# A change to a kernel

A Trainium2 kernel in Tile for eight cores. Each change is traced through the code before it is run; then its result is given, and at the end why.

## The inputs

From the reference program:

~~~python
kernel_name = 'mk_cond_seq_d1_seqx_r2_8215a7'
~~~

The reference program's inputs, by name, type and shape, before any split over the cores:

~~~text
x: bfloat16 [4, 1024, 512]
cond_1024: bfloat16 [4, 512]
L0_cond_g1: bfloat16 [1]
L0_cond_g2: bfloat16 [1]
L0_cond_gq: bfloat16 [1]
L0_cond_gk: bfloat16 [1]
L0_cond_Wqkv: bfloat16 [1536, 512]
L0_cond_bqkv: bfloat16 [1536]
L0_cond_Wproj: bfloat16 [512, 512]
L0_cond_bproj: bfloat16 [512]
L0_cond_Wfc1: bfloat16 [2048, 512]
L0_cond_bfc1: bfloat16 [2048]
L0_cond_Wfc2: bfloat16 [512, 2048]
L0_cond_bfc2: bfloat16 [512]
L0_cond_Wada: bfloat16 [3072, 512]
L0_cond_bada: bfloat16 [3072]
~~~

## The kernel

This version passes the check below.

~~~python
from contextlib import ExitStack
import concourse.bass as bass
import concourse.tile as tile
from concourse import mybir
from concourse.libnrt import (
    get_dma_mask_from_physical,
    logical_to_physical_core_id,
    PhysicalAddress,
)
from concourse.masks import make_identity
BF = mybir.dt.bfloat16
F32 = mybir.dt.float32
AF = mybir.ActivationFunctionType
ALU = mybir.AluOpType
I32 = mybir.dt.int32
ET = mybir.EngineType
D = 512
HD = 32
DM = 2048
T = 1024
CH = 256
NCH = 2
GROUPS = [list(range(8))]
def input_shard_spec() -> dict[str, tuple]:
    eight = ("core_a", "core_b", "hbm")
    return {"L0_cond_Wfc1": (eight, None), "L0_cond_Wfc2": (None, eight)}
def _bits(mask):
    return bin(mask).count("1")
def kernel(tc: tile.TileContext, ins: dict, outs: list) -> None:
    nc = tc.nc
    out = outs[0]
    x = ins["x"]
    cond = ins["cond_1024"]
    W = {k[len("L0_cond_"):]: v for k, v in ins.items() if k.startswith("L0_cond_")}
    pid = nc.partition_id()
    hh = pid % 2
    bb = pid // 2
    consts = tc.sbuf_pool(name="consts", bufs=1)
    sb = tc.sbuf_pool(name="sb", bufs=2)
    ps_sc = tc.psum_pool(name="ps_sc", bufs=2)
    ps_av = tc.psum_pool(name="ps_av", bufs=1)
    ps_m = tc.psum_pool(name="ps_m", bufs=2)
    with consts as cp, sb as sp, ps_sc as psc, ps_av as pav, ps_m as pm, nc.allow_low_precision(
        reason="bf16 storage"
    ):
        out_own = cp.tile([128, 4, D], BF, name="out_own")
        out_all = cp.tile([128, 8, 4, D], BF, name="out_all")
        w1T = cp.tile([128, 8, 4, 256], BF, name="w1T")
        w2T = cp.tile([128, 8, 2, D], BF, name="w2T")
        o_recv = [cp.tile([128, 2, CH], BF, name=f"o_recv{c}") for c in range(NCH)]
        o_send = [cp.tile([128, 2, CH], BF, name=f"o_send{c}") for c in range(NCH)]
        _body(tc, nc, locals())
def _body(tc, nc, env):
    g = dict(env)
    (cp, sp, psc, pav, pm) = (g["cp"], g["sp"], g["psc"], g["pav"], g["pm"])
    x, cond, W, out = g["x"], g["cond"], g["W"], g["out"]
    pid, hh, bb = g["pid"], g["hh"], g["bb"]
    w1T, w2T, o_recv, o_send, out_own, out_all = (
        g["w1T"], g["w2T"], g["o_recv"], g["o_send"], g["out_own"], g["out_all"])
    stack = ExitStack()
    stack2 = ExitStack()
    stack2.enter_context(tc.manual_schedule(engines={ET.PE, ET.Activation}))
    cc = stack.enter_context(tc.collective(
        replica_groups=GROUPS, shared_outs=[w1T[:], w2T[:]] + [t[:] for t in o_recv],
        sems=2 + NCH))
    w_sem, ex_sem = cc.sems[:2], cc.sems[2:2 + NCH]
    warm = cp.tile([128, 8], F32, name="warm")
    nc.vector.memset(warm[:], 0.0)
    nc.scalar.activation(warm[:], warm[:], AF.Tanh)
    c_r = cp.tile([4, 128], BF, name="c_r")
    nc.sync.dma_start(
        out=c_r[:], in_=cond[bass.ds(bb, 1), :].rearrange("o (t p) -> (o t) p", p=128))
    c_b = cp.tile([128, D], BF, name="c_b")
    vec = cp.tile([128, 128], BF, name="vec")
    nc.vector.memset(vec[:], 0.0)
    gsc = cp.tile([1, 3], BF, name="gsc")
    vecA = cp.tile([24, 128], BF, name="vecA")
    nc.scalar.dma_start(out=vecA[:], in_=W["bada"].rearrange("(t p) -> t p", p=128))
    g1_b = cp.tile([128, 1], BF, name="g1_b")
    nc.scalar.dma_start(
        out=g1_b[:], in_=W["g1"].rearrange("(o a) -> o a", o=1).broadcast_to([128, 1]))
    xv = x.rearrange("b (h t) d -> (b h) t d", h=2)
    xn = [cp.tile([128, 4, D], BF, name=f"xn{i}") for i in range(2)]
    for i in range(2):
        nc.sync.dma_start(
            out=xn[0][:, 2 * i:2 * i + 2, :],
            in_=xv[bass.ds(pid, 1), 256 * i:256 * i + 256].rearrange("o (n p) d -> p (o n) d", p=128))
        if i == 0:
            nc.sync.dma_start(out=c_b[:], in_=cond[bass.ds(bb, 1), :].broadcast_to([128, D]))
    wada = [cp.tile([128, 8, D], BF, name="wada0"), cp.tile([128, 16, D], BF, name="wada1")]
    wadv = W["Wada"].rearrange("(t p) d -> p t d", p=128)
    nc.scalar.dma_start(out=wada[0][:, 4:8, :], in_=wadv[:, 4:8, :])
    nc.sync.dma_start(out=wada[0][:, 0:4, :], in_=wadv[:, 0:4, :])
    nc.sync.dma_start(
        out=xn[1][:],
        in_=xv[bass.ds(bb * 2 + 1 - hh, 1)].rearrange("o (n p) d -> p (o n) d", p=128))
    wq = cp.tile([128, 6, D], BF, name="wq")
    wqv = W["Wqkv"].rearrange("(s h t p) d -> s h p t d", s=3, h=2, p=128)
    R_BQ, R_BPROJ, R_B1, R_B2 = 40, 44, 48, 64
    rowsv = lambda a: a.rearrange("(t p) -> t p", p=128)
    bqv = W["bqkv"].rearrange("(s h t p) -> s h t p", s=3, h=2, p=128)
    ident = cp.tile([128, 128], BF, name="ident")
    make_identity(nc, ident[:])
    for i, k in enumerate(("gq", "gk", "g2")):
        nc.gpsimd.dma_start(out=gsc[0:1, i:i + 1], in_=W[k].rearrange("(o a) -> o a", o=1))
    for s in range(2):
        nc.gpsimd.dma_start(
            out=vec[R_BQ + 2 * s:R_BQ + 2 * s + 2, :],
            in_=bqv[s][bass.ds(hh, 1)].rearrange("o t p -> (o t) p"))
    for s in (1, 0, 2):
        nc.sync.dma_start(
            out=wq[:, 2 * s:2 * s + 2, :],
            in_=wqv[s][bass.ds(hh, 1)].rearrange("o p t d -> p (o t) d"))
    bv_b = cp.tile([128, 256], BF, name="bv_b")
    nc.gpsimd.dma_start(
        out=bv_b[:],
        in_=bqv[2][bass.ds(hh, 1)].rearrange("o t p -> o (t p)").broadcast_to([128, 256]))
    nc.gpsimd.dma_start(out=vec[R_BPROJ:R_BPROJ + 4, :], in_=rowsv(W["bproj"]))
    nc.gpsimd.dma_start(out=vec[R_B1:R_B1 + 16, :], in_=rowsv(W["bfc1"]))
    nc.gpsimd.dma_start(out=vec[R_B2:R_B2 + 4, :], in_=rowsv(W["bfc2"]))
    w1n = cp.tile([128, 2, D], BF, name="w1n")
    w2n = cp.tile([128, 4, 256], BF, name="w2n")
    nc.sync.dma_start(out=w1n[:], in_=W["Wfc1"].rearrange("(t p) d -> p t d", p=128))
    nc.sync.dma_start(out=w2n[:], in_=W["Wfc2"].rearrange("(t p) f -> p t f", p=128))
    for i in range(4):
        nc.sync.dma_start(
            out=wada[1][:, 4 * i:4 * i + 4, :], in_=wadv[:, 8 + 4 * i:12 + 4 * i, :])
    wpn = cp.tile([128, 4, D], BF, name="wpn")
    wpv = W["Wproj"].rearrange("(t p) (h i) -> h p t i", p=128, h=2)
    nc.sync.dma_start(
        out=wpn[:, :, 0:256], in_=wpv[bass.ds(hh, 1)].rearrange("o p t i -> p (o t) i"))
    nc.sync.dma_start(
        out=wpn[:, :, 256:512], in_=wpv[bass.ds(1 - hh, 1)].rearrange("o p t i -> p (o t) i"))
    ones = cp.tile([128, 128], BF, name="ones")
    nc.vector.memset(ones[:], 1.0)
    blk = cp.tile([128, 4], BF, name="blk")
    nc.vector.memset(blk[:], 0.0)
    for r in range(4):
        nc.vector.memset(blk[32 * r:32 * r + 32, r:r + 1], 1.0)
    mhalf = cp.tile([128, 64], F32, name="mhalf")
    nc.vector.memset(mhalf[:], -0.5)
    wz = cp.tile([128, 512], BF, name="wz")
    nc.vector.memset(wz[:], 0.0)
    wps = pav.tile([128, 512], F32, name="wps", tag="po")
    for i in range(9):
        nc.tensor.matmul(wps[:], wz[:, 0:128], wz[:], start=True, stop=True)
    def big_ps(name, shape, dt):
        return psc.tile(shape, dt, name=name, tag="sc")
    def mis_ps(name, shape, dt):
        return pm.tile(shape, dt, name=name, tag="m")
    pc = mis_ps("pc", [128, 4], BF)
    nc.tensor.transpose(pc[:], c_r[:], ident[0:4, 0:4])
    cT = cp.tile([128, 4], F32, name="cT")
    nc.vector.tensor_copy(cT[:], pc[:])
    thT = cp.tile([128, 4], F32, name="thT")
    nc.scalar.activation(thT[:], cT[:], AF.Tanh, scale=0.5)
    nc.vector.tensor_scalar(thT[:], thT[:], 0.5, 0.5, ALU.mult, ALU.add)
    silT = cp.tile([128, 4], BF, name="silT")
    nc.vector.tensor_tensor(silT[:], thT[:], cT[:], ALU.mult)
    sil = cp.tile([128, D], F32, name="sil")
    nc.scalar.activation(sil[:], c_b[:], AF.Tanh, scale=0.5)
    nc.scalar.preload_act_table(AF.Sqrt)
    ada = cp.tile([128, 24], F32, name="ada")
    wadT = cp.tile([128, 2, 4, 512], BF, name="wadT", tag="hT")
    pada = pav.tile([128, 8], F32, name="pada", tag="psu")
    for hf in (1, 0):
        for d2 in range(2):
            pt = mis_ps("pt_wa", [128, 2, 512], BF)
            for e in range(2):
                for t in range(4):
                    dt = 2 * d2 + e
                    nc.tensor.transpose(
                        pt[:, e, t * 128:t * 128 + 128],
                        wada[0][:, 4 * hf + t, dt * 128:dt * 128 + 128], ident[:])
            nc.vector.tensor_copy(wadT[:, hf, 2 * d2:2 * d2 + 2, :], pt[:])
        for t in range(4):
            for dt in range(4):
                nc.tensor.matmul(
                    pada[:, 4 * hf + t:4 * hf + t + 1], wadT[:, hf, dt, t * 128:t * 128 + 128],
                    silT[:, dt:dt + 1], start=dt == 0, stop=dt == 3)
    def ada_rows(js):
        for j in js:
            jk = sp.tile([128, D], BF, name="jk")
            nc.vector.scalar_tensor_tensor(
                jk[:], wada[1][:, j - 8, :], 1.0, sil[:], ALU.mult, ALU.mult,
                accum_out=ada[:, j:j + 1])
    ssx = cp.tile([128, 8], F32, name="ssx")
    rsx = cp.tile([128, 8], F32, name="rsx")
    dg = cp.tile([128, 8, 128], BF, name="dg")
    for h in range(2):
        sl = slice(4 * h, 4 * h + 4)
        for i in range(4 * h, 4 * h + 4):
            junk = sp.tile([128, D], BF, name="junk")
            xi = xn[i // 4][:, i % 4, :]
            if i % 4 >= 2:
                nc.vector.scalar_tensor_tensor(
                    junk[:], xi, 1.0, xi, ALU.mult, ALU.mult, accum_out=ssx[:, i:i + 1])
            else:
                nc.scalar.activation(junk[:], xi, AF.Square, accum_out=ssx[:, i:i + 1])
        nc.scalar.activation(rsx[:, sl], ssx[:, sl], AF.Sqrt)
        nc.vector.tensor_scalar(rsx[:, sl], rsx[:, sl], 1e-12, None, ALU.max)
        nc.vector.reciprocal(rsx[:, sl], rsx[:, sl])
        for i in range(4 * h, 4 * h + 4):
            nc.vector.tensor_scalar(dg[:, i, :], ident[:], rsx[:, i:i + 1], None, ALU.mult)
    pva = mis_ps("pva", [128, 24], BF)
    nc.tensor.transpose(pva[:], vecA[:], ident[0:24, 0:24])
    bada = cp.tile([128, 24], F32, name="bada")
    nc.vector.tensor_copy(bada[:], pva[:])
    rD = float(D) ** 0.5
    sc1 = cp.tile([128, 4], F32, name="sc1")
    sc2 = cp.tile([128, 4], F32, name="sc2")
    def scales(s_t, off, g_):
        nc.vector.tensor_scalar(s_t[:], ada[:, off:off + 4], 1.0, rD, ALU.add, ALU.mult)
        nc.vector.tensor_scalar(s_t[:], s_t[:], g_, None, ALU.mult)
    nc.vector.tensor_tensor(ada[:, 0:8], pada[:], bada[:, 0:8], ALU.add)
    g1f = cp.tile([128, 1], F32, name="g1f")
    nc.vector.tensor_copy(g1f[:], g1_b[:])
    scales(sc1, 4, g1f[:])
    sh1 = ada[:, 0:4]
    wps = big_ps("wps2", [128, 512], F32)
    for i in range(6):
        nc.tensor.matmul(wps[:], wz[:, 0:128], wz[:], start=True, stop=True)
    wqT = cp.tile([128, 4, 768], BF, name="wqT")
    for dt in range(4):
        pt = mis_ps("pt_wq", [128, 768], BF)
        for j in (2, 3, 0, 1, 4, 5):
            nc.tensor.transpose(
                pt[:, 128 * j:128 * j + 128], wq[:, j, dt * 128:dt * 128 + 128], ident[:])
        if dt % 2 == 0:
            nc.vector.tensor_copy(wqT[:, dt, :], pt[:])
        else:
            nc.scalar.copy(wqT[:, dt, :], pt[:])
    hT = cp.tile([128, 4, T], BF, name="hT", tag="hT")
    for h in range(2):
        for d2 in range(2):
            if h == 0:
                pt = big_ps("pt_h", [128, 2, 512], F32)
                pts_ = [pt[:, 0], pt[:, 1]]
            elif d2 == 0:
                pts_ = [pav.tile([128, 512], F32, name="pt_h2", tag=t_)[:] for t_ in ("po", "psu")]
            else:
                pts_ = [mis_ps("pt_h3", [128, 512], F32)[:] for _ in range(2)]
            for e in range(2):
                dt = 2 * d2 + e
                for i in range(4):
                    nc.tensor.matmul(
                        pts_[e][:, i * 128:i * 128 + 128], xn[h][:, i, dt * 128:dt * 128 + 128],
                        dg[:, 4 * h + i, :], start=True, stop=True)
                if dt % 2 == 0:
                    nc.vector.tensor_scalar(
                        hT[:, dt, h * 512:h * 512 + 512], pts_[e], sc1[:, dt:dt + 1],
                        sh1[:, dt:dt + 1], ALU.mult, ALU.add)
                else:
                    nc.scalar.activation(
                        hT[:, dt, h * 512:h * 512 + 512], pts_[e], AF.Identity,
                        bias=sh1[:, dt:dt + 1], scale=sc1[:, dt:dt + 1])
    pv = mis_ps("pv", [128, 128], BF)
    nc.tensor.transpose(pv[:], vec[:], ident[:])
    vT = cp.tile([128, 128], F32, name="vT")
    nc.vector.tensor_copy(vT[:], pv[:])
    pg = mis_ps("pg", [128, 3], F32)
    nc.tensor.matmul(pg[:], ones[0:1, :], gsc[0:1, :], start=True, stop=True)
    gS = cp.tile([128, 3], F32, name="gS")
    nc.vector.tensor_copy(gS[:], pg[:])
    c_k = cp.tile([128, 1], F32, name="c_k")
    nc.vector.tensor_scalar(
        c_k[:], gS[:, 0:1], gS[:, 1:2], float(HD) ** 0.5, ALU.mult, ALU.mult)
    qkT = {}
    raw = {}
    sqs = {}
    pool_ins = []
    rnbs = {}
    v_sb = cp.tile([128, 8, 256], BF, name="v_sb")
    def rsqrt(dst, src, w):
        t = sp.tile([128, 64], F32, name="nt")[:, 0:w]
        nc.vector.tensor_scalar(
            t.bitcast(I32), src.bitcast(I32), 1, None, ALU.logical_shift_right)
        nc.vector.tensor_scalar(
            dst.bitcast(I32), t.bitcast(I32), -1, 0x5F3759DF, ALU.mult, ALU.add)
        for _ in range(3):
            nc.vector.tensor_tensor(t, dst, dst, ALU.mult)
            nc.vector.scalar_tensor_tensor(t, t, -0.5, src, ALU.mult, ALU.mult)
            nc.vector.scalar_tensor_tensor(dst, t, 1.5, dst, ALU.add, ALU.mult)
    def qk_mm(gr, s, h, mk):
        if h == 0:
            raw[s, gr] = cp.tile([128, T], BF, name=f"raw{s}{gr}", tag=f"raw{s}")
        pq = mk("pq", [128, 512], F32)
        for dt in range(4):
            nc.tensor.matmul(
                pq[:], wqT[:, dt, 256 * s + 128 * gr:256 * s + 128 * gr + 128],
                hT[:, dt, h * 512:h * 512 + 512], start=dt == 0, stop=dt == 3)
        bcol = vT[:, R_BQ + 2 * s + gr:R_BQ + 2 * s + gr + 1]
        sq = sp.tile([128, 512], BF, name="sq", bufs=4)
        rsl = raw[s, gr][:, h * 512:h * 512 + 512]
        if gr == 0:
            nc.scalar.activation(sq[:], pq[:], AF.Square, bias=bcol)
        nc.vector.tensor_scalar(rsl, pq[:], bcol, None, ALU.add)
        if gr == 1:
            pool_ins.append(nc.gpsimd.tensor_tensor(sq[:], rsl, rsl, ALU.mult))
        sqs[s, gr, h] = sq
    def qk_ss(gr):
        pss = mis_ps("pss", [128, 2, 8, 4], F32)
        for s in (1, 0):
            for i in range(8):
                nc.tensor.matmul(
                    pss[:, s, i, :], sqs[s, gr, i // 4][:, (i % 4) * 128:(i % 4) * 128 + 128],
                    blk[:], start=True, stop=True)
        ssq = cp.tile([128, 64], F32, name="ssq", tag="ssq")
        rn = cp.tile([128, 64], F32, name="rn", tag="rn")
        pssf = pss[:].rearrange("p s a b -> p (s a b)")
        if gr == 0:
            nc.scalar.activation(rn[:], pssf, AF.Sqrt)
            nc.vector.tensor_scalar(rn[:], rn[:], 1e-12, None, ALU.max)
            nc.vector.reciprocal(rn[:], rn[:])
        else:
            nc.vector.tensor_scalar(ssq[:], pssf, 1e-24, None, ALU.max)
            rsqrt(rn[:], ssq[:], 64)
        rnb = cp.tile([128, 2, 8, 4, HD], BF, name=f"rnb{gr}", tag="rnb")
        for s in (1, 0):
            dst = rnb[:, s].rearrange("p a b e -> p (a b) e")
            src = rn[:, 32 * s:32 * s + 32].unsqueeze(2).broadcast_to([128, 32, HD])
            if gr == 0 and s == 0:
                nc.scalar.copy(dst, src)
            else:
                nc.vector.tensor_copy(dst, src)
        rnbs[gr] = rnb
        for s in (0, 1):
            qkT[s, gr] = cp.tile([128, T], BF, name=f"qkT{s}{gr}")
    def qk_norm(gr, s, part, mk):
        tiles = [4 * part + i for i in range(4)] if s == 1 else [
            2 * part, 2 * part + 1, 4 + 2 * part, 5 + 2 * part]
        pb = mk("pb", [128, 2, 256], F32)
        for i, t in enumerate(tiles):
            nc.tensor.matmul(
                pb[:, i // 2, (i % 2) * 128:(i % 2) * 128 + 128],
                rnbs[gr][:, s, t].rearrange("p a e -> p (a e)"), ident[:], start=True, stop=True)
        view = lambda a: (
            a[:, part * 512:part * 512 + 512].rearrange("p (s t) -> p s t", s=2) if s == 1 else
            a[:].rearrange("p (s t) -> p s t", s=2)[:, :, part * CH:(part + 1) * CH])
        rsl, osl = view(raw[s, gr]), view(qkT[s, gr])
        if s == 1:
            return nc.vector.scalar_tensor_tensor(osl, rsl, c_k[:], pb[:], ALU.mult, ALU.mult)
        return nc.vector.tensor_tensor(osl, rsl, pb[:], ALU.mult)
    def v_part(i):
        pvv = mis_ps("pvv", [128, 2, 256], F32)
        for u in range(2):
            kt = 2 * i + u
            for dt in range(4):
                nc.tensor.matmul(
                    pvv[:, u, :], hT[:, dt, kt * 128:kt * 128 + 128], wqT[:, dt, 512:768],
                    start=dt == 0, stop=dt == 3 and i > 0)
            if i < 1:
                nc.tensor.matmul(
                    pvv[:, u, :], ones[0:1, :], bv_b[0:1, :], start=False, stop=True)
        if i < 1:
            nc.scalar.copy(v_sb[:, 2 * i:2 * i + 2, :], pvv[:])
        else:
            nc.vector.tensor_tensor(
                v_sb[:, 2 * i:2 * i + 2, :], pvv[:],
                bv_b[:].unsqueeze(1).broadcast_to([128, 2, 256]), ALU.add)
    incs = []
    def share(i):
        pt = mis_ps("pt_ws", [128, 1024], BF)
        for e in range(8):
            src = (w1n[:, e % 2, (e // 2) * 128:(e // 2) * 128 + 128] if i == 0 else
                   w2n[:, e % 4, (e // 4) * 128:(e // 4) * 128 + 128])
            nc.tensor.transpose(pt[:, e * 128:e * 128 + 128], src, ident[:])
        ws = cp.tile([128, 1024], BF, name=f"ws{i}")
        ins_ = nc.vector.tensor_copy(ws[:], pt[:])
        dst = (w1T, w2T)[i]
        incs.append(cc.remote_dma_broadcast_einops(
            dst[:].rearrange("p r a b -> p r (a b)"), ws[:],
            remote_sem=w_sem[i], repeat="R p f -> S p R f"))
        return ins_
    pts = {}
    acc = {}
    oos = {}
    def scores(n):
        c, gr, kt = n // 16, n // 8 % 2, n % 8
        qT = qkT[0, gr][:].rearrange("p (s t) -> p s t", s=2)[:, :, c * CH:(c + 1) * CH]
        kT = qkT[1, gr]
        scs = []
        for u in range(2):
            sc = big_ps("sc", [128, 2, 2, CH], F32)
            for w in range(2):
                r = 2 * u + w
                nc.tensor.matmul(
                    sc[:, w], kT[32 * r:32 * r + 32, kt * 128:kt * 128 + 128],
                    qT[32 * r:32 * r + 32], start=True, stop=True)
            scs.append(sc)
        return scs
    def av(n):
        c, gr, kt = n // 16, n // 8 % 2, n % 8
        if kt == 0:
            acc[0] = pav.tile([128, 2, CH], F32, name="po")
            acc[1] = pav.tile([128, 2, CH], F32, name="psu")
        po, psu = acc[0], acc[1]
        for r in range(4):
            nc.tensor.matmul(
                po[32 * r:32 * r + 32], v_sb[:, kt, gr * 128 + 32 * r:gr * 128 + 32 * r + 32],
                pts[n, r // 2][:, r % 2], start=kt == 0, stop=kt == 7,
                tile_position=(0, 32 * r))
        for r in range(4):
            nc.tensor.matmul(
                psu[32 * r:32 * r + 32], ones[:, 0:32],
                pts[n, r // 2][:, r % 2], start=kt == 0, stop=kt == 7,
                tile_position=(0, 32 * r))
        if kt == 7:
            rs = sp.tile([128, 2, CH], F32, name="rs")
            nc.scalar.activation(rs[:], psu[:], AF.Ln)
            nc.scalar.activation(rs[:], rs[:], AF.Exp, scale=-1.0)
            nc.vector.tensor_tensor(o_send[c][:, gr, :], po[:, 1, :], rs[:, 1, :], ALU.mult)
            oo = cp.tile([128, CH], BF, name=f"oo{c}{gr}")
            nc.vector.tensor_tensor(oo[:], po[:, 0, :], rs[:, 0, :], ALU.mult)
            oos[c, gr] = oo
    def step(n):
        if n < 32:
            scs = scores(n)
            for u in range(2):
                pts[n, u] = sp.tile([128, 2, 2, CH], BF, name="pt", bufs=6)
            nc.scalar.activation(pts[n, 0][:], scs[0][:], AF.Exp)
        if n > 0:
            av(n - 1)
        if n < 32:
            nc.scalar.activation(pts[n, 1][:], scs[1][:], AF.Exp)
    def send(c):
        for arm in tc.SwitchCoreId([mybir.EngineType.Pool], n=128):
            pa_ = PhysicalAddress.from_phys(int(arm) ^ 1)
            mask = get_dma_mask_from_physical(int(arm), int(arm) ^ 1)
            cc.remote_dma(
                o_recv[c][:], o_send[c][:], remote_sem=ex_sem[c], pid=pa_.pnc,
                routing_id=pa_.rid, dma_engine_mask=mask)
    def recv(c):
        cc.wait_inc(ex_sem[c], 16, acquire=[o_recv[c][:]])
    gb1 = cp.tile([128, 4], F32, name="gb1")
    gb2 = cp.tile([128, 4], F32, name="gb2")
    gm2b = cp.tile([128, D], F32, name="gm2b")
    sh2 = ada[:, 12:16]
    gm1 = ada[:, 8:12]
    gm2 = ada[:, 20:24]
    def ada_bias(a, b):
        nc.vector.tensor_tensor(ada[:, a:b], ada[:, a:b], bada[:, a:b], ALU.add)
    def late_ada():
        ada_bias(12, 24)
        scales(sc2, 16, gS[:, 2:3])
        nc.vector.tensor_tensor(gb2[:], gm2, vT[:, R_B2:R_B2 + 4], ALU.mult)
        gmb = cp.tile([128, 4], BF, name="gmb")
        nc.vector.tensor_copy(gmb[:], gm2)
        pb = mis_ps("pgm", [128, D], F32)
        for t in range(4):
            nc.tensor.matmul(
                pb[:, t * 128:t * 128 + 128], gmb[:, t:t + 1].broadcast_to([128, 128]), ident[:],
                start=True, stop=True)
        nc.vector.tensor_copy(gm2b[:], pb[:])
    wpT = cp.tile([128, 4, D], BF, name="wpT", tag="wq")
    xTb = cp.tile([128, 4, 512], BF, name="xTb", tag="xn1")
    def wp_part(it):
        pt = mis_ps("pt_wp", [128, 2, 512], BF)
        for e in range(2):
            for o in range(4):
                nc.tensor.transpose(
                    pt[:, e, o * 128:o * 128 + 128],
                    wpn[:, o, (2 * it + e) * 128:(2 * it + e) * 128 + 128], ident[:])
        return nc.vector.tensor_copy(wpT[:, 2 * it:2 * it + 2, :], pt[:])
    def x_part(dt):
        pt = mis_ps("pt_x", [128, 512], BF)
        for i in range(4):
            nc.tensor.transpose(
                pt[:, i * 128:i * 128 + 128], xn[0][:, i, dt * 128:dt * 128 + 128], ident[:])
        return nc.vector.tensor_copy(xTb[:, dt, :], pt[:])
    x2s, xss, sqs2, gls, us, rbs, rn2b = {}, {}, {}, {}, {}, {}, {}
    b1x = cp.tile([128, 16], F32, name="b1x")
    def shift_bias():
        sh2b = cp.tile([128, 4], BF, name="sh2b")
        nc.vector.tensor_copy(sh2b[:], sh2)
        pb = mis_ps("pb1", [128, 16], F32)
        for f in range(16):
            for dt in range(4):
                nc.tensor.matmul(
                    pb[:, f:f + 1], w1T[:, f // 2, dt, (f % 2) * 128:(f % 2) * 128 + 128],
                    sh2b[:, dt:dt + 1], start=dt == 0, stop=dt == 3)
        nc.vector.tensor_tensor(b1x[:], pb[:], vT[:, R_B1:R_B1 + 16], ALU.add)
    def proj_mm(c, o, pp, i):
        rhs = [oos[c, 0][:], oos[c, 1][:], o_recv[c][:, 0, :], o_recv[c][:, 1, :]]
        nc.tensor.matmul(
            pp, wpT[:, i, o * 128:o * 128 + 128], rhs[i], start=i == 0, stop=i == 3)
    def proj_out(c, o, pp):
        if o == 0:
            x2s[c] = cp.tile([128, 4, CH], BF, name=f"x2{c}")
            sqs2[c] = cp.tile([128, 4, CH], BF, name=f"sq2{c}", tag="sq2")
            xss[c] = cp.tile([128, 4, CH], BF, name=f"xs{c}", tag="xs")
        x2 = x2s[c]
        nc.vector.scalar_tensor_tensor(
            x2[:, o, :], pp, gm1[:, o:o + 1], xTb[:, o, c * CH:c * CH + CH],
            ALU.mult, ALU.add)
        nc.vector.tensor_scalar(xss[c][:, o, :], x2[:, o, :], sc2[:, o:o + 1], None, ALU.mult)
        eng = nc.gpsimd if c == 0 else nc.vector
        eng.tensor_tensor(sqs2[c][:, o, :], x2[:, o, :], x2[:, o, :], ALU.mult)
    def proj(c, o):
        pp = mis_ps("pp", [128, CH], F32)
        for i in range(4):
            proj_mm(c, o, pp[:], i)
        proj_out(c, o, pp[:])
    def norm2a(c):
        p2 = mis_ps("p2", [128, 2], F32)
        for i in range(2):
            for dt in range(4):
                nc.tensor.matmul(
                    p2[:, i:i + 1], sqs2[c][:, dt, i * 128:i * 128 + 128], ones[:, 0:1],
                    start=dt == 0, stop=dt == 3)
        ss2 = cp.tile([128, 2], F32, name=f"ss2{c}")
        nc.vector.tensor_scalar(ss2[:], p2[:], 1e-24, None, ALU.max)
        rn2 = cp.tile([128, 2], F32, name=f"rn2{c}")
        nc.gpsimd.tensor_tensor(rn2[:], ss2[:], mhalf[:, 0:2], ALU.pow)
        rn2b[c] = cp.tile([128, 2], BF, name=f"rn2b{c}")
        nc.vector.tensor_copy(rn2b[c][:], rn2[:])
    def norm2b(c):
        x2 = x2s[c]
        pb2 = mis_ps("pb2", [128, CH], F32)
        for i in range(2):
            nc.tensor.matmul(
                pb2[:, i * 128:i * 128 + 128], rn2b[c][:, i:i + 1].broadcast_to([128, 128]),
                ident[:], start=True, stop=True)
        rbs[c] = cp.tile([128, CH], F32, name=f"rb{c}", tag="rb")
        nc.vector.tensor_copy(rbs[c][:], pb2[:])
        for dt in range(4):
            nc.gpsimd.tensor_scalar(x2[:, dt, :], x2[:, dt, :], gb2[:, dt:dt + 1], None, ALU.add)
    def fc1_mm(c, f2, pfs):
        for e in range(2):
            f = 2 * f2 + e
            for dt in range(4):
                nc.tensor.matmul(
                    pfs[e], w1T[:, f // 2, dt, (f % 2) * 128:(f % 2) * 128 + 128],
                    xss[c][:, dt, :], start=dt == 0, stop=dt == 3)
    def rb_bc(c):
        return rbs[c][:].unsqueeze(1).broadcast_to([128, 2, CH])
    def gelu(c, f, src):
        nc.scalar.activation(gls[c][:, f, :], src, AF.Gelu_apprx_tanh, bias=b1x[:, f:f + 1])
    def fc1_0(f2):
        if f2 == 0:
            ugl = cp.tile([128, 2, 16, CH], BF, name="ugl0", tag="wada1")
            us[0], gls[0] = ugl[:, 0], ugl[:, 1]
        pf = mis_ps("pf", [128, 2, CH], F32)
        fc1_mm(0, f2, [pf[:, 0], pf[:, 1]])
        nc.vector.tensor_tensor(us[0][:, 2 * f2:2 * f2 + 2, :], pf[:], rb_bc(0), ALU.mult)
    def fc2(c, i, n0, n1):
        w = n1 - n0
        px = mis_ps("px", [128, w], BF)
        for dt in range(n0 // 128, n1 // 128):
            nc.tensor.transpose(
                px[:, dt * 128 - n0:dt * 128 - n0 + 128], x2s[c][:, dt, i * 128:i * 128 + 128],
                ident[:])
        pz = big_ps("pz", [128, w], F32)
        for f in range(16):
            nc.tensor.matmul(
                pz[:], gls[c][:, f, i * 128:i * 128 + 128], w2T[:, f // 2, f % 2, n0:n1],
                start=f == 0, stop=f == 15)
        zg = sp.tile([128, w], F32, name="zg", tag="zg")
        nc.vector.tensor_tensor(zg[:], pz[:], gm2b[:, n0:n1], ALU.mult)
        nc.vector.tensor_tensor(out_own[:, 2 * c + i, n0:n1], zg[:], px[:], ALU.add)
    outv = out.rearrange("b (h n p) d -> p (b h) n d", h=2, p=128)
    def gather(k, t0, nt, n0, n1, cc):
        out_sem = cc.sems
        sl = slice(t0, t0 + nt)
        cs = slice(n0, n1)
        for arm in tc.SwitchCoreId([mybir.EngineType.Pool], n=512):
            rank = arm.logical % 8
            me = int(arm) % 128
            dst = logical_to_physical_core_id(arm.logical - rank, arm.node_id_4)
            if rank:
                pa_ = PhysicalAddress.from_phys(dst, node_id=arm.node_id_4)
                cc.remote_dma(
                    out_all[:, rank, sl, cs], out_own[:, sl, cs], remote_sem=out_sem[k],
                    pid=pa_.pnc, routing_id=pa_.rid,
                    dma_engine_mask=get_dma_mask_from_physical(me, dst))
            else:
                n = sum(
                    _bits(get_dma_mask_from_physical(
                        logical_to_physical_core_id(arm.logical + r, arm.node_id_4), me))
                    for r in range(1, 8))
                cc.wait_inc(out_sem[k], n, acquire=[out_all[:]])
        nc.sync.dma_start(out=outv[:, 0, sl, cs], in_=out_own[:, sl, cs])
        for t in range(t0, t0 + nt):
            for i in range(2):
                rr = slice(1 + 4 * i, 5 + 3 * i)
                eng = nc.sync if k == 0 else (nc.sync, nc.scalar)[i]
                eng.dma_start(out=outv[:, rr, t, cs], in_=out_all[:, rr, t, cs])
    def memsets():
        with tc.issue_after(pool_ins[-1].ins):
            for r in range(1, 8):
                nc.gpsimd.memset(out_all[:, r], 0.0)
    def rows(after, js):
        with tc.issue_after(after.ins):
            ada_rows(js)
    def norms1():
        for a, b in ((1, 0), (0, 0), (1, 1), (0, 1)):
            last = qk_norm(1, a, b, mis_ps)
        memsets()
        with tc.issue_after(last.ins):
            nc.vector.tensor_scalar(sil[:], sil[:], 0.5, 0.5, ALU.mult, ALU.add)
            nc.vector.tensor_tensor(sil[:], sil[:], c_b[:], ALU.mult)
    def late_gate():
        ada_bias(8, 12)
        nc.vector.tensor_tensor(gb1[:], gm1, vT[:, R_BPROJ:R_BPROJ + 4], ALU.mult)
        for dt in range(4):
            nc.gpsimd.tensor_scalar(xTb[:, dt, :], xTb[:, dt, :], gb1[:, dt:dt + 1], None, ALU.add)
    sched = {
        0: [lambda: v_part(1)],
        1: [lambda: qk_mm(1, 1, 0, mis_ps)],
        2: [lambda: qk_mm(1, 1, 1, mis_ps)],
        3: [lambda: qk_mm(1, 0, 0, mis_ps)],
        4: [lambda: qk_mm(1, 0, 1, mis_ps), lambda: v_part(2)],
        5: [lambda: qk_ss(1)],
        6: [lambda: v_part(3)],
        7: [norms1],
        8: [lambda: rows(share(0), (8, 9))],
        9: [lambda: rows(share(1), (10, 11))],
        10: [lambda: rows(wp_part(0), (12, 13))],
        11: [lambda: rows(wp_part(1), (14, 15))],
        12: [lambda: rows(x_part(0), (16, 17))],
        13: [lambda: rows(x_part(1), (18, 19))],
        14: [lambda: rows(x_part(2), (20, 21))],
        15: [lambda: rows(x_part(3), (22, 23))],
        16: [late_gate, late_ada],
        19: [shift_bias],
        20: [lambda: proj(0, 0), lambda: proj(0, 1)],
        21: [lambda: proj(0, 2), lambda: proj(0, 3)],
        22: [lambda: norm2a(0)],
        23: [lambda: norm2b(0)],
    }
    for f2 in range(8):
        sched[24 + f2] = [lambda f2=f2: fc1_0(f2)]
    def steps(a, b):
        for n in range(a, b):
            step(n)
            for fn in sched.get(n, []):
                fn()
    for s_ in (1, 0):
        for h in range(2):
            qk_mm(0, s_, h, (big_ps, mis_ps)[h])
    qk_ss(0)
    nc.scalar.preload_act_table_set("natural_log_exp_and_others")
    v_part(0)
    qk_norm(0, 1, 0, big_ps)
    qk_norm(0, 0, 0, big_ps)
    qk_norm(0, 1, 1, mis_ps)
    qk_norm(0, 0, 1, mis_ps)
    steps(0, 18)
    send(0)
    recv(0)
    for i, t in enumerate((w1T, w2T)):
        cc.wait_inc(w_sem[i], incs[i], acquire=[t[:]])
    steps(18, 33)
    send(1)
    pps = [big_ps("pp1", [128, 2, 512], F32) for _ in range(2)]
    ppo = [pps[o // 2][:, o % 2, 0:CH] for o in range(4)]
    for o in range(4):
        for i in range(2):
            proj_mm(1, o, ppo[o], i)
    recv(1)
    for o in range(4):
        for i in range(2, 4):
            proj_mm(1, o, ppo[o], i)
        proj_out(1, o, ppo[o])
    for f in range(16):
        gelu(0, f, us[0][:, f, :])
    fc2(0, 0, 0, D)
    norm2a(1)
    fc2(0, 1, 0, D)
    norm2b(1)
    stack.close()
    cc2s = ExitStack()
    cc2 = cc2s.enter_context(tc.collective(
        replica_groups=GROUPS, shared_outs=[out_all[:]], sems=4))
    cc2.wait_entry_barrier(synchronizes=[out_all[:]])
    gather(0, 0, 2, 0, D, cc2)
    gls[1] = cp.tile([128, 16, CH], BF, name="gl1", tag="wada0")[:]
    u1 = {}
    def fc1_1(f2):
        pf = big_ps("pf1", [128, 2, CH], F32)
        fc1_mm(1, f2, [pf[:, 0], pf[:, 1]])
        u1[f2] = (pf, sp.tile([128, 2, CH], BF, name="u1", tag="pt", bufs=6))
    def fc1_1b(f2):
        pf, u = u1[f2]
        nc.vector.tensor_tensor(u[:], pf[:], rb_bc(1), ALU.mult)
        for e in range(2):
            gelu(1, 2 * f2 + e, u[:, e, :])
    for f2 in range(8):
        fc1_1(f2)
        fc1_1b(f2)
    fc2(1, 0, 0, D)
    gather(1, 2, 1, 0, D, cc2)
    fc2(1, 1, 0, 256)
    gather(2, 3, 1, 0, 256, cc2)
    fc2(1, 1, 256, D)
    gather(3, 3, 1, 256, D, cc2)
    cc2s.close()
    stack2.close()
~~~

## The check

Each version is built for the chip and then run in the instruction-level simulator with its race detector on. The run must end, and the outputs must be finite and agree with the reference within bounds. A version can fail by a data race, a semaphore race, a deadlock, NaN or inf, wrong values, a read of memory that it has not written, or a refusal by the build. The simulator fills memory that was never written with NaN and refuses most reads of bytes that still belong to an earlier tile. Tile gives a tile its slot at its first write; tiles of one tag take their slots in the order in which the code first writes them, while other ready work may be reordered; a deadlock over slots is found when the kernel is built.

## Change 1, to the kernel above

~~~diff
--- before.py
+++ after.py
@@ -173,6 +173,8 @@
                         pt[:, e, t * 128:t * 128 + 128],
                         wada[0][:, 4 * hf + t, dt * 128:dt * 128 + 128], ident[:])
             nc.vector.tensor_copy(wadT[:, hf, 2 * d2:2 * d2 + 2, :], pt[:])
+        for _ in range(4 if hf else 3):
+            nc.tensor.matmul(wps[:], wz[:, 0:128], wz[:], start=True, stop=True)
         for t in range(4):
             for dt in range(4):
                 nc.tensor.matmul(
@@ -217,21 +219,22 @@
     nc.vector.tensor_copy(g1f[:], g1_b[:])
     scales(sc1, 4, g1f[:])
     sh1 = ada[:, 0:4]
-    wps = big_ps("wps2", [128, 512], F32)
-    for i in range(6):
-        nc.tensor.matmul(wps[:], wz[:, 0:128], wz[:], start=True, stop=True)
     wqT = cp.tile([128, 4, 768], BF, name="wqT")
-    for dt in range(4):
-        pt = mis_ps("pt_wq", [128, 768], BF)
-        for j in (2, 3, 0, 1, 4, 5):
-            nc.tensor.transpose(
-                pt[:, 128 * j:128 * j + 128], wq[:, j, dt * 128:dt * 128 + 128], ident[:])
-        if dt % 2 == 0:
-            nc.vector.tensor_copy(wqT[:, dt, :], pt[:])
+    def wq_part(d2, js):
+        w = 128 * len(js)
+        pt = mis_ps("pt_wq", [128, 2, w], BF)
+        for e in range(2):
+            for u, j in enumerate(js):
+                nc.tensor.transpose(
+                    pt[:, e, 128 * u:128 * u + 128],
+                    wq[:, j, (2 * d2 + e) * 128:(2 * d2 + e) * 128 + 128], ident[:])
+        dst = wqT[:, 2 * d2:2 * d2 + 2, 128 * js[0]:128 * js[0] + w]
+        if d2 == 0:
+            nc.vector.tensor_copy(dst, pt[:])
         else:
-            nc.scalar.copy(wqT[:, dt, :], pt[:])
+            nc.scalar.copy(dst, pt[:])
     hT = cp.tile([128, 4, T], BF, name="hT", tag="hT")
-    for h in range(2):
+    def h_part(h):
         for d2 in range(2):
             if h == 0:
                 pt = big_ps("pt_h", [128, 2, 512], F32)
@@ -254,6 +257,10 @@
                     nc.scalar.activation(
                         hT[:, dt, h * 512:h * 512 + 512], pts_[e], AF.Identity,
                         bias=sh1[:, dt:dt + 1], scale=sc1[:, dt:dt + 1])
+    h_part(0)
+    for d2 in range(2):
+        wq_part(d2, (0, 1, 2, 3))
+    h_part(1)
     pv = mis_ps("pv", [128, 128], BF)
     nc.tensor.transpose(pv[:], vec[:], ident[:])
     vT = cp.tile([128, 128], F32, name="vT")
@@ -470,16 +477,17 @@
         return nc.vector.tensor_copy(xTb[:, dt, :], pt[:])
     x2s, xss, sqs2, gls, us, rbs, rn2b = {}, {}, {}, {}, {}, {}, {}
     b1x = cp.tile([128, 16], F32, name="b1x")
-    def shift_bias():
-        sh2b = cp.tile([128, 4], BF, name="sh2b")
+    def shift_bias(h):
+        sh2b = cp.tile([128, 4], BF, name=f"sh2b{h}")
         nc.vector.tensor_copy(sh2b[:], sh2)
-        pb = mis_ps("pb1", [128, 16], F32)
-        for f in range(16):
+        pb = mis_ps("pb1", [128, 8], F32)
+        for f in range(8 * h, 8 * h + 8):
             for dt in range(4):
                 nc.tensor.matmul(
-                    pb[:, f:f + 1], w1T[:, f // 2, dt, (f % 2) * 128:(f % 2) * 128 + 128],
+                    pb[:, f % 8:f % 8 + 1], w1T[:, f // 2, dt, (f % 2) * 128:(f % 2) * 128 + 128],
                     sh2b[:, dt:dt + 1], start=dt == 0, stop=dt == 3)
-        nc.vector.tensor_tensor(b1x[:], pb[:], vT[:, R_B1:R_B1 + 16], ALU.add)
+        nc.vector.tensor_tensor(
+            b1x[:, 8 * h:8 * h + 8], pb[:], vT[:, R_B1 + 8 * h:R_B1 + 8 * h + 8], ALU.add)
     def proj_mm(c, o, pp, i):
         rhs = [oos[c, 0][:], oos[c, 1][:], o_recv[c][:, 0, :], o_recv[c][:, 1, :]]
         nc.tensor.matmul(
@@ -559,7 +567,7 @@
         nc.vector.tensor_tensor(zg[:], pz[:], gm2b[:, n0:n1], ALU.mult)
         nc.vector.tensor_tensor(out_own[:, 2 * c + i, n0:n1], zg[:], px[:], ALU.add)
     outv = out.rearrange("b (h n p) d -> p (b h) n d", h=2, p=128)
-    def gather(k, t0, nt, n0, n1, cc):
+    def gather(k, t0, nt, n0, n1, cc, own=None):
         out_sem = cc.sems
         sl = slice(t0, t0 + nt)
         cs = slice(n0, n1)
@@ -579,57 +587,57 @@
                         logical_to_physical_core_id(arm.logical + r, arm.node_id_4), me))
                     for r in range(1, 8))
                 cc.wait_inc(out_sem[k], n, acquire=[out_all[:]])
-        nc.sync.dma_start(out=outv[:, 0, sl, cs], in_=out_own[:, sl, cs])
-        for t in range(t0, t0 + nt):
-            for i in range(2):
-                rr = slice(1 + 4 * i, 5 + 3 * i)
-                eng = nc.sync if k == 0 else (nc.sync, nc.scalar)[i]
-                eng.dma_start(out=outv[:, rr, t, cs], in_=out_all[:, rr, t, cs])
-    def memsets():
-        with tc.issue_after(pool_ins[-1].ins):
-            for r in range(1, 8):
-                nc.gpsimd.memset(out_all[:, r], 0.0)
+        with tc.If(pid == 0):
+            if own is not None:
+                a, b = own
+                nc.scalar.dma_start(out=outv[:, 0, a:b, :], in_=out_own[:, a:b, :])
+            for t in range(t0, t0 + nt):
+                nc.sync.dma_start(out=outv[:, 1:8, t, cs], in_=out_all[:, 1:8, t, cs])
     def rows(after, js):
         with tc.issue_after(after.ins):
             ada_rows(js)
-    def norms1():
-        for a, b in ((1, 0), (0, 0), (1, 1), (0, 1)):
-            last = qk_norm(1, a, b, mis_ps)
-        memsets()
+    def sil_late():
+        last = qk_norm(1, 1, 1, mis_ps)
         with tc.issue_after(last.ins):
             nc.vector.tensor_scalar(sil[:], sil[:], 0.5, 0.5, ALU.mult, ALU.add)
             nc.vector.tensor_tensor(sil[:], sil[:], c_b[:], ALU.mult)
+    def idle_mm():
+        w_ = mis_ps("wi", [128, 512], F32)
+        nc.tensor.matmul(w_[:], wz[:, 0:128], wz[:], start=True, stop=True)
     def late_gate():
         ada_bias(8, 12)
         nc.vector.tensor_tensor(gb1[:], gm1, vT[:, R_BPROJ:R_BPROJ + 4], ALU.mult)
         for dt in range(4):
             nc.gpsimd.tensor_scalar(xTb[:, dt, :], xTb[:, dt, :], gb1[:, dt:dt + 1], None, ALU.add)
     sched = {
-        0: [lambda: v_part(1)],
+        0: [lambda: v_part(1), lambda: qk_norm(0, 1, 1, mis_ps)],
         1: [lambda: qk_mm(1, 1, 0, mis_ps)],
         2: [lambda: qk_mm(1, 1, 1, mis_ps)],
         3: [lambda: qk_mm(1, 0, 0, mis_ps)],
         4: [lambda: qk_mm(1, 0, 1, mis_ps), lambda: v_part(2)],
         5: [lambda: qk_ss(1)],
         6: [lambda: v_part(3)],
-        7: [norms1],
-        8: [lambda: rows(share(0), (8, 9))],
-        9: [lambda: rows(share(1), (10, 11))],
-        10: [lambda: rows(wp_part(0), (12, 13))],
-        11: [lambda: rows(wp_part(1), (14, 15))],
-        12: [lambda: rows(x_part(0), (16, 17))],
-        13: [lambda: rows(x_part(1), (18, 19))],
-        14: [lambda: rows(x_part(2), (20, 21))],
-        15: [lambda: rows(x_part(3), (22, 23))],
-        16: [late_gate, late_ada],
-        19: [shift_bias],
+        7: [lambda: qk_norm(1, 1, 0, mis_ps), lambda: qk_norm(1, 0, 0, mis_ps)],
+        8: [lambda: share(0)],
+        9: [sil_late, lambda: rows(share(1), (8, 9))],
+        10: [lambda: rows(wp_part(0), (10, 11))],
+        11: [lambda: rows(wp_part(1), (12, 13))],
+        12: [lambda: rows(x_part(0), (14, 15)), lambda: rows(x_part(1), (16, 17))],
+        13: [lambda: rows(x_part(2), (18, 19)), lambda: rows(x_part(3), (20, 21))],
+        14: [lambda: rows(qk_norm(0, 0, 1, mis_ps), (22, 23))],
+        15: [lambda: qk_norm(1, 0, 1, mis_ps), late_gate],
+        16: [late_ada],
+        17: [idle_mm],
+        18: [lambda: shift_bias(0)],
+        19: [lambda: shift_bias(1)],
         20: [lambda: proj(0, 0), lambda: proj(0, 1)],
         21: [lambda: proj(0, 2), lambda: proj(0, 3)],
-        22: [lambda: norm2a(0)],
-        23: [lambda: norm2b(0)],
+        22: [idle_mm],
+        23: [lambda: norm2a(0)],
+        24: [lambda: norm2b(0), lambda: fc1_0(0)],
     }
-    for f2 in range(8):
-        sched[24 + f2] = [lambda f2=f2: fc1_0(f2)]
+    for f2 in range(1, 6):
+        sched[25 + f2] = [lambda f2=f2: fc1_0(f2)]
     def steps(a, b):
         for n in range(a, b):
             step(n)
@@ -638,18 +646,18 @@
     for s_ in (1, 0):
         for h in range(2):
             qk_mm(0, s_, h, (big_ps, mis_ps)[h])
+    for d2 in range(2):
+        wq_part(d2, (4, 5))
     qk_ss(0)
     nc.scalar.preload_act_table_set("natural_log_exp_and_others")
     v_part(0)
     qk_norm(0, 1, 0, big_ps)
     qk_norm(0, 0, 0, big_ps)
-    qk_norm(0, 1, 1, mis_ps)
-    qk_norm(0, 0, 1, mis_ps)
     steps(0, 18)
     send(0)
-    recv(0)
     for i, t in enumerate((w1T, w2T)):
         cc.wait_inc(w_sem[i], incs[i], acquire=[t[:]])
+    recv(0)
     steps(18, 33)
     send(1)
     pps = [big_ps("pp1", [128, 2, 512], F32) for _ in range(2)]
@@ -657,6 +665,8 @@
     for o in range(4):
         for i in range(2):
             proj_mm(1, o, ppo[o], i)
+    for f2 in range(6, 8):
+        fc1_0(f2)
     recv(1)
     for o in range(4):
         for i in range(2, 4):
@@ -673,7 +683,7 @@
     cc2 = cc2s.enter_context(tc.collective(
         replica_groups=GROUPS, shared_outs=[out_all[:]], sems=4))
     cc2.wait_entry_barrier(synchronizes=[out_all[:]])
-    gather(0, 0, 2, 0, D, cc2)
+    gather(0, 0, 2, 0, D, cc2, (0, 2))
     gls[1] = cp.tile([128, 16, CH], BF, name="gl1", tag="wada0")[:]
     u1 = {}
     def fc1_1(f2):
@@ -689,10 +699,10 @@
         fc1_1(f2)
         fc1_1b(f2)
     fc2(1, 0, 0, D)
-    gather(1, 2, 1, 0, D, cc2)
+    gather(1, 2, 1, 0, D, cc2, (2, 3))
     fc2(1, 1, 0, 256)
     gather(2, 3, 1, 0, 256, cc2)
     fc2(1, 1, 256, D)
-    gather(3, 3, 1, 256, D, cc2)
+    gather(3, 3, 1, 256, D, cc2, (3, 4))
     cc2s.close()
     stack2.close()
~~~

### Trace

1. Hunks in diff order, effects only.
- Ada loop: 4 then 3 extra matmuls into `wps` (pool `pav`, tag "po").
- `wps2` removed. The `wqT` build becomes `wq_part(d2, js)` with `pt_wq` of [128, 2, w] BF, tag "m". The `hT` loop becomes `h_part(h)`, called around `wq_part(d2, (0,1,2,3))`.
- `shift_bias(h)`: `pb1` is [128, 8], with `sh2b0`/`sh2b1` and `b1x` written in halves.
- `gather`: `own` argument, output DMAs under `tc.If(pid == 0)`; `memsets` removed.
- `norms1` is split. `sched` is rearranged: `qk_norm(0, 1, 1)` to entry 0, `qk_norm(0, 0, 1)` to entry 14, `qk_norm(1, 0, 1)` to entry 15. `fc1_0` calls are redistributed.
- Before the steps: `wq_part(d2, (4, 5))` added, two `qk_norm(0, ., 1)` calls removed. After step 17, the `w_sem` waits precede `recv(0)`.
- `fc1_0(6)` and `fc1_0(7)` follow `send(1)`; the `gather` calls pass `own`.

2. Extra `wps` matmuls. Does "po" still belong to `wps`? The next "po" tile is `pt_h2` in `h_part(1)`, written after the ada loop in PE order. `pada` has tag "psu", a different bank, so `start=True` on `wps` does not clear its bits. `wz` is set by `nc.vector.memset(wz[:], 0.0)`.

3. `wq_part`. For js of four, w = 512 and `pt_wq` holds 2·512·2 = 2048 bytes, one bank. For (4, 5), w = 256 and it holds 1024 bytes. Destinations are `wqT[:, 0:2 or 2:4, 0:512]` and then `512:768`, matching `256 * s + 128 * gr` and `wqT[:, dt, 512:768]`. The first reader of columns 512:768 is `v_part(0)`, after `wq_part(d2, (4, 5))`. `wpT` shares tag "wq" with `wq`, but its first write is at step 10, after the last transpose out of `wq`.

4. `h_part`. `hT` shares its tag with `wadT`, whose last readers are the `pada` matmuls, earlier on PE. `h_part(0)` takes two "sc" tiles of two banks each; `h_part(1)` takes "po", "psu" and two "m" tiles. Each is emptied by DVE or ACT work whose inputs exist by then, so these slots turn over.

5. Moved `qk_norm` calls, needs first. For s = 1 part 1, the view is columns 512:1024, needed from kt = 4. For gr = 0 that is step 4, and entry 0 is earlier. For gr = 1 it is step 12, and `sil_late` at 9 is earlier. For s = 0 part 1, the view selects chunk c = 1, needed at n = 16 for gr = 0 (entry 14) and n = 24 for gr = 1 (entry 15). So every score matmul has its operand written earlier in the code.

6. Are the inputs of the moved calls still there? `qk_norm(gr, s, part)` reads `raw[s, gr]` and `rnbs[gr]`. Their allocations are
`raw[s, gr] = cp.tile([128, T], BF, name=f"raw{s}{gr}", tag=f"raw{s}")` and
`rnb = cp.tile([128, 2, 8, 4, HD], BF, name=f"rnb{gr}", tag="rnb")`.
`cp` is the pool `consts` with `bufs=1`. So raw00 and raw01 share one slot, raw10 and raw11 another, and rnb0 and rnb1 a third. The diff leaves these lines alone: the offset between its hunks at 257 and 477 stays at +7.

7. Tag raw1 by hand. raw10's last reader is now `qk_norm(0, 1, 1)` in entry 0. raw11 is first written by `qk_mm(1, 1, 0)` in entry 1. The old tile's last read precedes the new tile's first write, so this slot is handed over.

8. Tag raw0 by hand. raw00 is read by `qk_norm(0, 0, 0)` before the steps and by `qk_norm(0, 0, 1)` in entry 14. raw01 is first written in entry 3 by `qk_mm(1, 0, 0)`: `nc.vector.tensor_scalar(rsl, pq[:], bcol, None, ALU.add)`. That write needs the single slot, free only after all accessors of raw00, including the DVE `tensor_tensor(osl, rsl, pb[:], ALU.mult)` of entry 14.

9. Could the entry 14 instruction run ahead of step 3? DVE is not among the manually scheduled engines, so it might be reordered. But that instruction reads `pb`, filled by PE matmuls of entry 14, and `tc.manual_schedule(engines={ET.PE, ET.Activation})` keeps PE in code order. PE must first pass entry 5, where `qk_ss(1)` reads `sqs[0, 1, 0]`. That `sq` is written by `nc.gpsimd.tensor_tensor(sq[:], rsl, rsl, ALU.mult)`, reading the raw01 that never obtains its slot.

10. The circle: raw01's first write waits for raw00's release; the release waits for the DVE product of entry 14; that waits for PE matmuls of entry 14; those stand behind the PE matmuls of entry 5; those wait for `sq`, hence for raw01's first write. No schedule opens it.

11. Tag rnb closes a second circle. rnb1 is first written in `qk_ss(1)` at entry 5, while rnb0 is still to be read at entry 14 by the matmul on `rnbs[gr][:, s, t]` with gr = 0. `qk_norm(1, 1, 0)` in entry 7 puts PE matmuls that need rnb1 ahead of entry 14. In the older order, both part-1 calls stood before `steps(0, 18)`, so neither circle existed.

12. Removed memsets: does a core read an unwritten `out_all`? Its DMA reads are now inside `tc.If(pid == 0)`, and rank 0 waits on `out_sem[k]` with `acquire=[out_all[:]]`. The `own` ranges (0,2), (2,3), (3,4) cover the four tiles of `out_own`, the last after both halves of `fc2(1, 1, ...)`. How the conditional block interacts with the manual schedule is not shown in the printed lines.

13. `shift_bias(0)` and `shift_bias(1)` fill `b1x` columns 0:8 and 8:16 at entries 18 and 19, after the `w_sem` waits. `fc1_0` covers f2 = 0 at entry 24, 1 to 5 at 26 to 30, and 6 and 7 after `send(1)`: eight in all, before the gelu loop. ugl0 takes tag wada1 at entry 24, after the last `rows` at 14.

14. Weighing: steps 8 to 10 give a slot cycle certain on every schedule, with step 11 a second of the same kind. It concerns slot assignment, so it should be met while the kernel is built, ahead of any run-time fault. The forecast is a deadlock, from `qk_norm(0, 0, 1)` at entry 14 keeping raw00 and rnb0 alive past the first writes of raw01 and rnb1.

Verdict before the run: it deadlocks (chance of passing: 3 in 100).

### Result

The version deadlocked.

~~~text
concourse.bass_interp.DeadlockException: Deadlock detected!
Tile raw01_624 (needed by I-631, InstTensorScalarPtr from kernel.py::304) is waiting for a slot of tag 'raw0' of pool 'consts' (bufs=1); all of that tag's slots are held by raw00_444.
Tile pvv_659 (needed by I-660, InstMatmult from kernel.py::356) is waiting for a slot of tag 'm' of pool 'ps_m' (bufs=2); all of that tag's slots are held by pq_625, pq_651.
If the tiles on a line above must be live at the same time, raise bufs= for their tag or give some of them another tag.
Core 0, ins I-632, InstTensorTensor from kernel.py::306 deadlocked waiting for instruction I-631, InstTensorScalarPtr from kernel.py::304 to complete in instruction I-632
Core 0, ins I-658, InstTensorTensor from kernel.py::306 deadlocked waiting for instruction I-657, InstTensorScalarPtr from kernel.py::304 to complete in instruction I-658
Core 0, ins I-658, InstTensorTensor from kernel.py::306 deadlocked waiting for instruction I-632, InstTensorTensor from kernel.py::306 to start in instruction I-658
Core 0, ins I-661, InstMatmult from kernel.py::356 deadlocked waiting for instruction I-660, InstMatmult from kernel.py::356 to start in instruction I-661
Core 0, ins I-662, InstMatmult from kernel.py::356 deadlocked waiting for instruction I-661, InstMatmult from kernel.py::356 to start in instruction I-662
Core 0, ins I-666, InstMatmult from kernel.py::356 deadlocked waiting for instruction I-663, InstMatmult from /op
~~~

## Trying a fix

Steps 8 and 10 found that raw01_624, needed by I-631, cannot take tag 'raw0' from raw00_444; the message adds that I-632 waits behind it, and that pq_625 and pq_651 hold tag 'm' against pvv_659. Step 11's rnb circle is mended too. The message is cut at its end.

~~~diff
--- before.py
+++ after.py
@@ -291,5 +291,6 @@
     def qk_mm(gr, s, h, mk):
         if h == 0:
-            raw[s, gr] = cp.tile([128, T], BF, name=f"raw{s}{gr}", tag=f"raw{s}")
+            raw[s, gr] = cp.tile(
+                [128, T], BF, name=f"raw{s}{gr}", tag="dg" if (s, gr) == (0, 1) else f"raw{s}")
         pq = mk("pq", [128, 512], F32)
         for dt in range(4):
@@ -323,5 +324,6 @@
             nc.vector.tensor_scalar(ssq[:], pssf, 1e-24, None, ALU.max)
             rsqrt(rn[:], ssq[:], 64)
-        rnb = cp.tile([128, 2, 8, 4, HD], BF, name=f"rnb{gr}", tag="rnb")
+        rnb = cp.tile(
+            [128, 2, 8, 4, HD], BF, name=f"rnb{gr}", tag="wada0" if gr == 1 else "rnb")
         for s in (1, 0):
             dst = rnb[:, s].rearrange("p a b e -> p (a b) e")
~~~

raw01 takes the 2048 bytes of dg, last read in h_part(1); rnb1 takes 4096 of the 8192 bytes of wada0, between the ada transposes and gl1. Both circles open, entries 14 and 15 stay, and no space is added, where about 208 KiB is nearly full. What may still hide is a fault in the output DMAs under tc.If(pid == 0), or in out_all without its memsets. Chance of passing: 84 in 100.

The patched version passed the check.

The run confirms that separate slots for raw01 and rnb1 end the deadlock; the patched version was not run on a chip. The patch cures the fault for the check and keeps the late calls of entries 14 and 15. raw01 now waits for the last use of dg, rnb1 for that of wada0, and gl1 for that of rnb1. Neither hunk was tested alone, so the rnb hunk is not proven necessary. The forecast's doubts about `tc.If(pid == 0)` and the removed memsets brought no failure.

## Why change 1 failed

A tile's last use must not depend on the first write of a later tile that can only take its slot. Here the last use of raw00 is the product in entry 14. Its matmuls stand on PE behind earlier ones that wait for the first write of raw01, and tag 'raw0' has one slot. The message names raw00 as the holder and raw01 as the tile that waits; the way from one to the other through PE's order is read from the code. Before the change, the four gr = 0 norms all stood before `steps(0, 18)`, ahead of every gr = 1 write to these tags.

On a chip. The build stops while the instructions are being ordered, so no program exists and nothing reaches a chip.

The trace in hindsight. Step 8 decided it. Step 1 is too wide in its last clause: three of the four `gather` calls pass `own`, and `gather(2, 3, 1, 0, 256, cc2)` does not; the forecast does not rest on it. Step 10 put the PE obstacle at the matmuls of entry 5, which holds; the message shows a closer one, at the "m" slots, which the trace did not list. Step 11's second cycle is not named by the message and was not run alone; the patched version lacks it, since rnb1 no longer takes the slot of rnb0. Step 12 left the conditional block under the manual schedule open; the first result does not reach it, and the patched version, which keeps the block, passed the check.

To carry over. When a change moves a consumer later in a manually ordered kernel, list every tile it reads, and for each tag check that this read does not depend on the first write of a later tile that can only take its slot: with one slot that is the next tile of the tag, with N slots a later tile that finds all of that tag's slots held, when none of the other slots can come free before its first write. Such a dependence can run through an engine kept in code order, as it does through PE here. Then check which PSUM slots the stalled writer keeps held.
